# RWKV mixing, quantised linear, spectral long convolution and routed experts

A Trainium2 kernel in raw Bass, and a series of changes to it. Each change is traced through the code, then its result is given.

The kernel runs two blocks of raw engine programs over four chunks of 256 steps for two batches. The first block does the RWKV mixing, the quantised linear layer and the start of the long convolution; the second finishes the convolution and runs the routed experts over eight jobs. For the convolution, PE transforms a chunk half into two PSUM banks with `forward_half`, DVE multiplies it by the taps in `products` through the scratch `tt` and the three-slot buffer `abc`, and PE turns it back with `inverse_half`. The semaphores `fwd_done`, `prod_done`, `Z_ready`, `inv_done` and `gate_done` order these engines by running counts, and `Steps` counts DVE instructions so that DVE can wait for its own results. The second block also passes PE results to ACT through a ring of four PSUM banks whose numbers follow from `order`.

## The inputs

The reference program's inputs, by name, type and shape:

~~~text
L0_attn_hidden: float32 [2, 1024, 128]
L0_attn_Wk: float32 [128, 128]
L0_attn_Wv: float32 [128, 128]
L0_attn_Wr: float32 [128, 128]
L0_attn_Wo: float32 [128, 128]
L0_attn_time_decay: float32 [128]
L0_attn_time_first: float32 [128]
L0_attn_time_mix_key: float32 [128]
L0_attn_time_mix_value: float32 [128]
L0_attn_time_mix_receptance: float32 [128]
L0_ffn_kernel: bfloat16 [128, 128]
L0_ffn_input_scale: float32 [1]
L0_ffn_kernel_scale: float32 [1]
L0_ffn_bias: bfloat16 [128]
L1_attn_W_in: float32 [512, 128]
L1_attn_conv_w: float32 [256, 4]
L1_attn_conv_b: float32 [256]
L1_attn_k_ssm: float32 [256, 512]
L1_attn_D_skip: float32 [256]
L1_attn_W_out: float32 [128, 256]
L1_ffn_w_r1: float32 [128, 32]
L1_ffn_b_r1: float32 [32]
L1_ffn_w_r2: float32 [32, 8]
L1_ffn_b_r2: float32 [8]
L1_ffn_w_h1: float32 [128, 32]
L1_ffn_b_h1: float32 [32]
L1_ffn_w_h2: float32 [32, 1]
L1_ffn_b_h2: float32 [1]
L1_ffn_expert_w1: float32 [8, 256, 64]
L1_ffn_expert_b1: float32 [8, 64]
L1_ffn_expert_w2: float32 [8, 64, 384]
L1_ffn_expert_b2: float32 [8, 384]
L1_ffn_w_s1: float32 [256, 64]
L1_ffn_b_s1: float32 [64]
L1_ffn_w_s2: float32 [64, 384]
L1_ffn_b_s2: float32 [384]
L1_ffn_shared_weight: float32 []
L1_ffn_w_f1: float32 [128, 256]
L1_ffn_b_f1: float32 [256]
L1_ffn_w_f2: float32 [256, 128]
L1_ffn_b_f2: float32 [128]
L1_ffn_integration_weight: float32 [128]
L1_ffn_mu: float32 [128]
~~~

## The kernel

This version passes the check below. Parts that the changes do not touch are left out, as marked.

~~~python
from contextlib import ExitStack
import numpy as np
import concourse.bass as bass
from concourse import mybir
ALU = mybir.AluOpType
ACT = mybir.ActivationFunctionType
F32 = mybir.dt.float32
BF16 = mybir.dt.bfloat16
U32 = mybir.dt.uint32
P = 128
BATCH = 2
SEQ = 1024
WIN = 256
CHUNKS = SEQ // WIN
TOK = BATCH * WIN
TILES = TOK // P
HALVES = WIN // P
INNER = 256
CC = INNER // P
TAPS = 4
KLEN = 512
EXPERTS = 8
HID = 64
PAIRS = EXPERTS * HID // P
CTRL = 3 * P
ROUNDS = 2
RING = 4
LIVE = 3
HU = PAIRS + 1
BETA, GATE, ALPHA = 1, 2, 0
SEATS = (0, 7, 1, 2, 3, 4, 5, 6)
TILES_HM = 2 * PAIRS - 1
RING_HM = 12
JOBS = ((0, 0), (0, 1), (1, 0), (2, 0), (1, 1), (3, 0), (2, 1), (3, 1))
NJ = len(JOBS)
TAIL = ("f1a", "f1b", "h1", "f2", "halt")
SLOTS = 3
RHID = 32
EPS = 1e-5
DT = 0.1
RATIO_TOP = 60.0
# ... lines 42 to 45 left out
V_ALL = 23
W_K, W_V, W_R, W_O = 0, P, 2 * P, 3 * P
W_A = 4 * P
W_IN, W_OUT = 0, 2 * INNER
W_B = W_OUT + CC * P
W_R1, W_H1 = 0, RHID
W_RH = 2 * RHID
# ... lines 53 to 57 left out
W_C = W_E2 + PAIRS * CTRL
R_CONV, R_R2 = 0, INNER
R_ALL = R_R2 + EXPERTS
B_SIN, B_SK, B_SW, B_BH2 = range(4)
B_ALL = 4
C_ID, C_FWD = 0, P
C_INV = C_FWD + HALVES * 2 * WIN
C_EG = C_INV + 4 * WIN
C_E24 = C_EG + PAIRS
C_RANK = C_E24 + 1
C_PM = C_RANK + EXPERTS
C_ALL = C_PM + 3
S_ONE = 0
S_ALL = P
# ... lines 72 to 90 left out
class Steps:
    def __init__(self, eng, sem):
        self.eng, self.sem, self.base, self.n = eng, sem, 0, 0
    def chunk(self, c, per):
        self.base, self.n, self.per = c * per, 0, per
    def go(self, ins):
        ins.then_inc(self.sem, 1)
        self.n += 1
    def wait(self):
        self.eng.wait_ge(self.sem, self.base + self.n)
    def link(self, ins):
        self.go(ins)
        self.wait()
    def end(self):
        assert self.n == self.per, (self.n, self.per)
def variance(dve, steps, y, scratch, var_ready):
    stats, mv, ve, rstd = scratch
    tiles = y.shape[1]
    for j in range(tiles):
        steps.go(dve.bn_stats(stats[:, j, :], y[:, j, :]))
    steps.wait()
    steps.go(dve.memset(ve[:, :], EPS))
    for j in range(tiles):
        steps.go(dve.bn_aggr(mv[:, j, :], stats[:, j, :]))
    steps.wait()
    dve.tensor_tensor(ve[:, :], mv[:, :, 1], ve[:, :], ALU.add).then_inc(var_ready, 1)
def normalise(dve, steps, y, dst, scratch, ready):
# ... lines 118 to 123 left out
    ins.then_inc(ready, 1)
def after(eng, sem, count):
    if not isinstance(count, int) or count > 0:
        eng.wait_ge(sem, count)
def two_layers(nc, x_tok, x_feat, vecs, bias8, rows, bcast, biasE, w_a, w_b, k_time, d_skip, w_c, w64, w32, const, consts, out):
    ds = bass.ds
    with ExitStack() as keep:
        def sb(name, shape, dt=F32, stack=keep):
            return stack.enter_context(nc.sbuf_tensor(name, shape, dt))
        def ps(name, shape, dt=F32, stack=keep):
            return stack.enter_context(nc.psum_tensor(name, shape, dt))
        def sem(name):
            return keep.enter_context(nc.semaphore(name))
        PIECES = BATCH + CC
# ... lines 138 to 171 left out
        SPN = BATCH * INNER
# ... lines 173 to 176 left out
        fwd_done = sem("fwd_done")
        prod_done = sem("prod_done")
        Z_ready = sem("Z_ready")
        inv_done = sem("inv_done")
        gate_done = sem("gate_done")
        out_done = sem("out_done")
        res_read = sem("res_read")
        b_var = sem("b_var")
        b_rstd = sem("b_rstd")
        x3_ready = sem("x3_ready")
        b_steps = sem("b_steps")
        bsteps = Steps(None, b_steps)
        def forward_half(pe, c, e, banks, ahead=0):
            after(pe, prod_done, 2 * c + e - ahead)
            for ri in range(2):
                for kh in range(HALVES):
                    ins = pe.matmul(banks[ri][:, :].rearrange("p (b c) -> p b c", b=BATCH), cst[:, C_FWD + kh * 2 * WIN + (2 * ri + e) * P:][:, 0:P],
                                    xtm[:, c, kh:kh + HALVES + 1:HALVES, :], start=(kh == 0), stop=(kh == HALVES - 1))
            ins.then_inc(fwd_done, 1)
        def inverse_half(pe, c, cc, dst):
            pe.wait_ge(Z_ready, 4 * (c + 1))
            z = abc[:, max(c - 1, 0) % 3, :, :, :]
            for b in range(BATCH):
                for e in range(2):
                    for ri in range(2):
                        at = ri if c == 0 else 1 - ri
                        ins = pe.matmul(dst[:, b * WIN:(b + 1) * WIN], z[:, e, at, b * INNER + cc * P:b * INNER + (cc + 1) * P],
                                        cst[:, C_INV + (2 * ri + e) * WIN:][:, 0:WIN], start=(e == 0 and ri == 0), stop=(e == 1 and ri == 1))
            ins.then_inc(inv_done, 1)
        def project_block(pe, c, dst):
            pe.wait_ge(gate_done, CC * (c + 1))
            for j in range(TILES):
                for cc in range(CC):
                    ins = pe.matmul(dst[:, j * P:(j + 1) * P], ys[:, cc, j * P:(j + 1) * P], wout[:, cc * P:(cc + 1) * P],
                                    start=(cc == 0), stop=(cc == CC - 1))
            ins.then_inc(out_done, 1)
        def products(dve, c, e, banks, between=None):
            s = bsteps
            s.eng = dve
            wide = lambda a: a.rearrange("p (b c) -> p b c", b=BATCH)
            both = lambda a: a.rearrange("p r (b c) -> p r b c", b=BATCH)
            taps = lambda d, ri: spec[:, e, ri, d, :].unsqueeze(1).to_broadcast([P, BATCH, INNER])
            taps2 = lambda d: spec[:, e, :, d, :].unsqueeze(2).to_broadcast([P, 2, BATCH, INNER])
            x2 = lambda a: a.unsqueeze(1).to_broadcast([P, 2, BATCH, INNER])
            xr, xi = wide(banks[0][:, :]), wide(banks[1][:, :])
            now, late, last = abc[:, c % 3, e, :, :], abc[:, (c + 1) % 3, e, :, :], abc[:, (c - 1) % 3, e, :, :]
            dve.wait_ge(fwd_done, 2 * c + e + 1)
            if c == 0:
                s.go(dve.tensor_tensor(both(now), x2(xr), taps2(0), ALU.mult))
            else:
                s.wait()
                s.link(dve.tensor_tensor(both(tt[:, :, :]), x2(xr), taps2(0), ALU.mult))
                s.link(dve.tensor_tensor(now, now, tt[:, :, :], ALU.add))
            s.go(dve.tensor_tensor(wide(tt[:, 0, :]), xi, taps(0, 1), ALU.mult))
            if c < CHUNKS - 1:
                s.link(dve.tensor_tensor(wide(tt[:, 1, :]), xi, taps(0, 0), ALU.mult))
            else:
                dve.tensor_tensor(wide(tt[:, 1, :]), xi, taps(0, 0), ALU.mult).then_inc(prod_done, 1)
                dve.wait_ge(prod_done, 2 * c + e + 1)
                s.wait()
            if c == 0:
                dve.tensor_tensor(now[:, 0, :], now[:, 0, :], tt[:, 0, :], ALU.subtract).then_inc(Z_ready, 1)
                dve.tensor_tensor(now[:, 1, :], now[:, 1, :], tt[:, 1, :], ALU.add).then_inc(Z_ready, 1)
                dve.wait_ge(Z_ready, 2 * (e + 1))
            else:
                s.go(dve.tensor_tensor(now[:, 0, :], now[:, 0, :], tt[:, 0, :], ALU.subtract))
                s.link(dve.tensor_tensor(now[:, 1, :], now[:, 1, :], tt[:, 1, :], ALU.add))
                if between:
                    between()
                    s.wait()
                dve.wait_ge(Z_ready, 4 * c)
                dve.wait_ge(inv_done, CC * c)
                dve.tensor_tensor(last[:, 1, :], now[:, 0, :], last[:, 1, :], ALU.subtract if e == 0 else ALU.add).then_inc(Z_ready, 1)
                dve.tensor_tensor(last[:, 0, :], now[:, 1, :], last[:, 0, :], ALU.add if e == 0 else ALU.subtract).then_inc(Z_ready, 1)
            if c < CHUNKS - 1:
                s.go(dve.tensor_tensor(both(late), x2(xr), taps2(1), ALU.mult))
                s.go(dve.tensor_tensor(wide(tt[:, 0, :]), xi, taps(1, 1), ALU.mult))
                dve.tensor_tensor(wide(tt[:, 1, :]), xi, taps(1, 0), ALU.mult).then_inc(prod_done, 1)
                dve.wait_ge(prod_done, 2 * c + e + 1)
                s.wait()
                s.go(dve.tensor_tensor(late[:, 0, :], late[:, 0, :], tt[:, 0, :], ALU.subtract))
                s.go(dve.tensor_tensor(late[:, 1, :], late[:, 1, :], tt[:, 1, :], ALU.add))
        def gate(dve, c, cc, src):
            dve.wait_ge(inv_done, CC * c + cc + 1)
            dve.tensor_tensor(ys[:, cc, :], src[:, :], zs[:, c, cc, :], ALU.mult).then_inc(gate_done, 1)
# ... lines 262 to 277 left out
        with ExitStack() as st:
# ... lines 279 to 290 left out
            DTD, DOM, DRI, DRK, DSS, DTOP = 0, 1, 4, 5, 6, 7
# ... lines 292 to 377 left out
            def pair(ap2):
                return ap2.rearrange("p (b t) -> p b t", b=BATCH)
# ... lines 380 to 383 left out
            def valid(c):
                return not isinstance(c, int) or 0 <= c < CHUNKS
            def turns(eng, one, ahead=0):
                for c in range(CHUNKS + 2):
                    one(c)
            @block.sync
            def _(sp):
                sp.dma_start(vec[:, :], vecs).then_inc(vec_in, 16)
                sp.dma_start(wa[:, :], w_a).then_inc(vec_in, 16)
                sp.dma_start(k8[:, :], bias8[0:P, :]).then_inc(q_in, 16)
                sp.dma_start(kbias[:, :], bias8[P:P + 1, :].rearrange("a n -> (a n)").partition_broadcast(P)).then_inc(q_in, 16)
                sp.dma_start(bcs[:, :], bcast[0:B_ALL].partition_broadcast(P)).then_inc(q_in, 16)
                sp.dma_start(bconv[:, :], bcast[B_ALL:B_ALL + TAPS * INNER].partition_broadcast(P)).then_inc(q_in, 16)
                sp.dma_start(hT[:, :, 1 + WIN:1 + SEQ], x_feat[:, :, WIN:SEQ]).then_inc(a_in, 16)
                sp.dma_start(wrh[:, :], w_c[:, 0:W_RH]).then_inc(c_in, 16)
                sp.dma_start(ws2[:, :], w64).then_inc(c_in, 16)
                sp.dma_start(w32s[:, :], w32).then_inc(c_in, 16)
                sp.dma_start(wout[:, :], w_b[:, W_OUT:W_B]).then_inc(wout_in, 16)
                sp.wait_ge(wo_done, CHUNKS)
                sp.wait_ge(spec_done, 4)
                sp.dma_start(wc[:, :], w_c[:, W_RH:W_RH + W_C]).then_inc(c_in, 16)
            @block.scalar
            def _(act):
# ... lines 407 to 432 left out
                def one(c):
                    if valid(c):
                        act.wait_ge(kvr_done, c + 1)
                        after(act, rwkv_ready, c)
                        act.activation(vsb[:, :], psv[:, :], ACT.Copy)
                        act.activation(thr[:, :], psr[:, :], ACT.Tanh, scale=0.5).then_inc(kv_copied, 1)
                    if valid(c - 2):
                        act.wait_ge(rstd2, c - 1)
# ... lines 441 to 461 left out
                    if valid(c - 1):
                        act.wait_ge(x1_turned, c)
                        act.activation(xbf[:, :], pst[:, :], ACT.Copy).then_inc(xbf_ready, 1)
                        act.wait_ge(xbf_ready, c)
                        act.activation(q32[:, :], xbf[:, :], ACT.Identity, scale=der[:, DRI:DRI + 1]).then_inc(xs_ready, 1)
                    pieces(c - 2, (1, 2))
                    if valid(c - 1):
                        act.wait_ge(lin_done, c)
                        act.activation(flat(y1b[:, :, :]), psf[:, :], ACT.Identity, scale=der[:, DSS:DSS + 1]).then_inc(y1b_ready, 1)
                    pieces(c - 2, (3,))
                    if c < 2:
# ... lines 473 to 478 left out
            def _(pe):
                def project(c):
                    if valid(c):
                        if c == 1:
                            pe.wait_ge(a_in, 16)
                        after(pe, k_copied, c)
                        pe.matmul(psk[:, :], wmix[:, 0, 0, :], cur(hT, c), start=True, stop=False)
                        pe.matmul(psk[:, :], wmix[:, 1, 0, :], prev(hT, c), start=False, stop=True).then_inc(k_done, 1)
                        after(pe, kv_copied, c)
                        for q, dst in ((1, psv), (2, psr)):
                            pe.matmul(dst[:, :], wmix[:, 0, q, :], cur(hT, c), start=True, stop=False)
                            ins = pe.matmul(dst[:, :], wmix[:, 1, q, :], prev(hT, c), start=False, stop=True)
                        ins.then_inc(kvr_done, 1)
                def pieces(c, some):
                    if valid(c):
                        for n in some:
                            if n == 0:
# ... lines 496 to 498 left out
                                pe.wait_ge(spec_kept, 4)
                            after(pe, piece_kept, c * PIECES + n)
                            project_piece(pe, psp[:, :], n).then_inc(piece_done, 1)
                def one(c):
                    if valid(c - 1):
                        if c == 1:
                            pe.wait_ge(weights_mixed, 7)
                        pe.wait_ge(rwkv_ready, c)
                        after(pe, x1_ready, c - 1)
                        for j in range(TILES):
                            at = (c - 1) * WIN + 1 + j % HALVES * P
                            pe.matmul(pso[:, j * P:(j + 1) * P], hT[:, j // HALVES, at:at + P], ident, start=True, stop=False)
                            ins = pe.matmul(pso[:, j * P:(j + 1) * P], rwkv[:, j * P:(j + 1) * P], wa[:, W_O:W_O + P], start=False, stop=True)
                        ins.then_inc(wo_done, 1)
                    project(c + 1)
                    if c == CHUNKS - 1:
                        pe.wait_ge(kv_copied, CHUNKS)
                        pe.wait_ge(piece_kept, BATCH)
                        forward_half(pe, 0, 0, (psk, psv))
                    if c == CHUNKS + 1:
                        inverse_half(pe, 0, 0, pst)
                        inverse_half(pe, 0, 1, psf)
                    if valid(c - 2):
                        pe.wait_ge(x2_ready, c - 1)
                        after(pe, h2_kept, c - 2)
                        for j in range(TILES):
                            ins = pe.transpose(pst2[:, j * P:(j + 1) * P], xall[:, (c - 2) * TILES + j, :], ident)
                        ins.then_inc(x2_turned, 1)
                    pieces(c - 2, (0,))
                    if c == CHUNKS + 1:
                        pe.wait_ge(wout_in, 16)
                        project_block(pe, 0, psv)
                    if valid(c - 1):
                        pe.wait_ge(x1_ready, c)
                        for j in range(TILES):
                            ins = pe.transpose(pst[:, j * P:(j + 1) * P], x1[:, j, :], ident)
                        ins.then_inc(x1_turned, 1)
                    pieces(c - 2, (1, 2))
                    if c == CHUNKS:
                        forward_half(pe, 0, 1, (psk, psv))
                        forward_half(pe, 1, 0, (psr, pso), 1)
                    if valid(c - 1):
                        pe.wait_ge(xq_ready, c)
                        for j in range(TILES):
                            ins = pe.matmul(psf[:, j * P:(j + 1) * P], xq[:, j * P:(j + 1) * P], kq[:, :], start=True, stop=True)
                        ins.then_inc(lin_done, 1)
                    pieces(c - 2, (3,))
                    if c < 2:
                        if c == 0:
                            pe.wait_ge(consts_in, 5 * 16)
                            pe.wait_ge(taps_ready, 1)
                        for m in (2 * c, 2 * c + 1):
                            after(pe, spec_kept, m)
                            for kh in range(HALVES):
                                ins = pe.matmul(psp[:, :].rearrange("p (d c) -> p d c", d=2), cst[:, C_FWD + kh * 2 * WIN + m * P:][:, 0:P],
# ... lines 554 to 558 left out
                project(0)
                turns(pe, one, ahead=1)
            @block.gpsimd
            def _(pool):
                pool.memset(hT[:, :, 0:1], 0.0).then_inc(columns_set, 1)
                pool.memset(neghalf[:, :], -0.5)
                pool.memset(der[:, DTOP:DTOP + 1], RATIO_TOP)
                pool.memset(mx[:, :, 0:1], -1e38)
                pool.memset(num[:, :, 0:1], 0.0)
                pool.memset(den[:, :, 0:1], 0.0)
                pool.memset(h2T[:, :, 0:TAPS - 1], 0.0).then_inc(columns_set, 1)
                pool.wait_ge(columns_set, 2)
                def factors(scratch, ready):
                    stats, mv, ve, rstd, shift = scratch
                    power.go(pool.tensor_scalar(shift[:, :], mv[:, :, 0], -1.0, None, ALU.mult))
                    power.link(pool.tensor_tensor(rstd[:, :], ve[:, :], neghalf[:, :], ALU.pow))
                    pool.tensor_tensor(shift[:, :], shift[:, :], rstd[:, :], ALU.mult).then_inc(ready, 1)
                def one(c):
                    if valid(c - 1):
                        pool.wait_ge(var1, c)
                        after(pool, x1_ready, c - 1)
                        factors(norms[0], rstd1)
                    if valid(c - 1):
                        pool.wait_ge(var2, c)
                        after(pool, x2_ready, c - 1)
                        factors(norms[1], rstd2)
                power = Steps(pool, power_steps)
                turns(pool, one)
                pool.wait_ge(b_var, 1)
                pool.tensor_tensor(normB[3][:, :], normB[2][:, :], neghalf[:, :], ALU.pow).then_inc(b_rstd, 1)
            REC, MID, END = 6, 13, 10
            @block.vector
            def _(dve):
# ... lines 592 to 594 left out
                for q in range(3):
                    for k, scale in enumerate((vec[:, V_MIX + q:V_MIX + q + 1], der[:, DOM + q:DOM + q + 1])):
                        dve.tensor_scalar(wmix[:, k, q, :], wa[:, q * P:(q + 1) * P], scale, None, ALU.mult).then_inc(weights_mixed, 1)
                dve.tensor_scalar(wa[:, W_O:W_O + P], wa[:, W_O:W_O + P], 0.5, None, ALU.mult).then_inc(weights_mixed, 1)
                def split(src, dst, masks, ready):
                    n, width = src.shape
# ... lines 601 to 613 left out
                def taps():
                    dve.wait_ge(b_in, 3 * 16)
                    dve.tensor_tensor(kt[0:1, 0, :], kt[0:1, 0, :], dskip[:, :], ALU.add).then_inc(taps_ready, 1)
# ... lines 617 to 647 left out
                def output_end(c):
                    rec.wait()
                    rec.link(dve.scalar_tensor_tensor(dn[:, :], thr[:, :], 1.0, dn[:, :], ALU.add, ALU.mult))
                    dve.tensor_tensor(rwkv[:, :], ta[:, :], dn[:, :], ALU.mult).then_inc(rwkv_ready, 1)
                    rec.end()
                def residual_mid(c):
                    mid.chunk(c, MID)
                    dve.wait_ge(wo_done, c + 1)
                    after(dve, rstd1, c)
                    variance(dve, mid, pso[:, :].rearrange("p (j d) -> p j d", j=TILES), norms[0][0:4], var1)
                def rounded(c):
                    dve.wait_ge(xs_ready, c + 1)
                    round_fp8(mid, q32[:, :], xq[:, :], qm[:, :], lambda ins: ins.then_inc(xq_ready, 1))
                    mid.end()
                def residual_end(c):
                    end.chunk(c, END)
                    dve.wait_ge(y1b_ready, c + 1)
                    end.link(dve.tensor_tensor(y2b[:, :, :], y1b[:, :, :], kbias[:, :].unsqueeze(1).to_broadcast([P, TILES, P]), ALU.add))
                    after(dve, x2_ready, c)
                    dve.wait_ge(x1_ready, c + 1)
                    dve.tensor_tensor(y2[:, :, :], x1[:, :, :], y2b[:, :, :], ALU.add).then_inc(y2_ready, 1)
# ... lines 669 to 671 left out
                def one(c):
# ... lines 673 to 688 left out
                        output_end(c)
                        residual_end(c - 1)
                    if c == CHUNKS:
                        products(dve, 0, 0, (psk, psv))
                        rounded(c - 1)
                        split(bef[:, :], be2split[0:3 * EXPERTS, :], cst[:, C_PM:C_PM + 3], late_split)
                        residual_end(c - 1)
                        products(dve, 0, 1, (psk, psv))
                    if c == CHUNKS + 1:
                        def gates():
                            gate(dve, 0, 0, pst)
                            gate(dve, 0, 1, psf)
                        products(dve, 1, 0, (psr, pso), gates)
                        residual(dve, 0, psv)
                        long_norm(dve, 0)
                dve.wait_ge(row_in, 16)
                split(rowf[:, :], rowsplit[:, :], vec[:, V_PM3:V_PM3 + 3], bias_split)
                dve.wait_ge(decay_exp, 1)
                s.link(dve.tensor_scalar(der[:, DTD:DTD + 1], der[:, DTD:DTD + 1], -1.0, None, ALU.mult))
                dve.wait_ge(columns_set, 2)
                turns(dve, one)
        TSW, SW, HSW, NSW, BH2, SWDT = range(6)
        with ExitStack() as s2:
            buf = lambda name, shape, dt=F32: s2.enter_context(nc.sbuf_tensor(name, shape, dt))
# ... lines 713 to 748 left out
            Xb = [s2.enter_context(nc.psum_tensor(f"specbank{i}", [P, 512], F32)) for i in range(2)]
            Yb = [s2.enter_context(nc.psum_tensor(f"timebank{i}", [P, 512], F32)) for i in range(2)]
            ring = [s2.enter_context(nc.psum_tensor(f"ring{i}", [P, 512], F32)) for i in range(RING)]
            S = {n: sem("m_" + n) for n in (
                "scal_set sw_tanh ident_cast picked gap_ready tg_ready full kept hm_ready xn_ready "
                "refined y_turned c_var c_rstd out_ready out_sent oh_ready biases_doubled steps").split()}
            block = s2.enter_context(nc.Block())
            def order(turn, route_hidden, logits, spread, hidden, pair, shared, tail, forward, inverse, project_out, turn_back):
                def hiddens(j):
                    for e in range(HU):
                        hidden(j, e)
                def beta(j):
                    pair(j, BETA)
                    shared(j, BETA, GATE)
                def alpha(j):
                    pair(j, ALPHA)
                    shared(j, ALPHA)
                def whole_tail(j):
                    for what in TAIL:
                        tail(j, what)
                turn(0)
                route_hidden(0)
                hiddens(0)
                logits(0)
                forward(1, 1)
                spread(0)
                beta(0)
                pair(0, GATE)
                inverse(1, 0)
                tail(0, "f1a")
                tail(0, "f1b")
                inverse(1, 1)
                tail(0, "h1")
                tail(0, "f2")
                project_out(1)
                tail(0, "halt")
                forward(2, 0)
                hiddens(1)
                turn(1)
                route_hidden(1)
                beta(1)
                logits(1)
                alpha(1)
                forward(2, 1)
                spread(1)
                hiddens(2)
# ... lines 795 to 803 left out
                tail(1, "halt")
                forward(3, 0)
                turn(2)
                route_hidden(2)
                turn_back(1)
                hiddens(3)
                logits(2)
                pair(2, GATE)
                spread(2)
                whole_tail(2)
                beta(3)
                forward(3, 1)
                hiddens(4)
                pair(3, GATE)
# ... lines 818 to 854 left out
                def spread(c):
                    for k in range(4):
                        count("spread", c, k)
                def pair(j, part):
                    count("ctl", j, 1, part)
                    count("ctl", j, 2, part)
# ... lines 861 to 867 left out
            N = numbers()
# ... lines 869 to 878 left out
            MIXED = PAIRS - 1
            @block.sync
            def _(sp):
                sp.dma_start(be2split[HID:HID + 3 * EXPERTS, :], be2split[0:3 * EXPERTS, :]).then_inc(S["biases_doubled"], 16)
                for j, (c, rnd) in enumerate(JOBS):
                    if rnd == 0:
                        continue
                    sp.wait_ge(S["out_ready"], rounds_done(j) + 1)
                    for b in range(BATCH):
                        sp.dma_start(out[b, c * WIN:(c + 1) * WIN, :].rearrange("(h p) d -> p h d", p=P),
                                     xall[:, c * TILES + b * HALVES:c * TILES + (b + 1) * HALVES, :]).then_inc(S["out_sent"], 16)
                sp.wait_ge(S["out_sent"], CHUNKS * BATCH * 16)
            @block.gpsimd
            def _(pool):
                def pow_long(c):
                    pool.wait_ge(b_var, c + 1)
                    pool.tensor_tensor(normB[3][:, :], normB[2][:, :], neghalf[:, :], ALU.pow).then_inc(b_rstd, 1)
                def pow_last(k):
                    pool.wait_ge(S["c_var"], k + 1)
                    pool.tensor_tensor(normC[3][:, :], normC[2][:, :], neghalf[:, :], ALU.pow).then_inc(S["c_rstd"], 1)
                pow_long(1)
                pow_long(2)
                pow_last(0)
                pow_long(3)
                for k in range(1, CHUNKS):
                    pow_last(k)
            @block.tensor
            def _(pe):
                turned_back = [0]
                inverses = [1]
                def bank(n):
                    after(pe, S["kept"], n - RING)
                    return ring[n % RING]
                def turn(c):
                    dst = bank(N["turn", c])
                    pe.wait_ge(x3_ready, c + 1)
                    for q in range(TILES):
                        ins = pe.transpose(dst[:, q * P:(q + 1) * P], xall[:, c * TILES + q, :], ident)
                    ins.then_inc(S["full"], 1)
                def route_hidden(c):
                    dst = bank(N["route", c])
                    pe.wait_ge(S["kept"], N["turn", c])
                    pe.matmul(dst[0:RHID, :], wrh[:, W_R1:W_R1 + RHID], x3T(c), start=True, stop=True).then_inc(S["full"], 1)
                def logits(c):
                    dst = bank(N["logits", c])
                    pe.wait_ge(S["kept"], N["route", c])
                    for q in range(TILES):
                        at = dst[:, q * EXPERTS:(q + 1) * EXPERTS]
                        pe.matmul(at, g1[:, q * P:(q + 1) * P], w32s[:, 0:EXPERTS], start=True, stop=False)
                        ins = pe.matmul(at, ones3, rowsplit[:, R_R2:R_ALL], start=False, stop=True)
                    ins.then_inc(S["full"], 1)
# ... lines 930 to 952 left out
                    dst = bank(N["hid", j, e])
                    ins = pe.matmul(dst[:, :], wc[:, at:at + P], x3T(c) if rnd == 0 else xs(c), start=True, stop=(rnd == 0))
                    if rnd == 1:
                        ins = pe.matmul(dst[:, :], wc[:, at + more:at + more + P], vs(c), start=False, stop=True)
                    ins.then_inc(S["full"], 1)
                def pair(j, part):
                    c, rnd = JOBS[j]
                    first, second = bank(N["ctl", j, 1, part]), bank(N["ctl", j, 2, part])
                    cols = slice(part * P, (part + 1) * P)
                    if j == 0:
                        pe.wait_ge(S["biases_doubled"], 16)
                    pe.wait_ge(S["oh_ready"], c + 1)
                    pe.matmul(first[:, :], be2split[0:3 * EXPERTS, cols], ohT[0:3 * EXPERTS, c % 2, :], start=True, stop=False)
                    pe.matmul(second[:, :], be2split[HID:HID + 3 * EXPERTS, cols], ohT[HID:HID + 3 * EXPERTS, c % 2, :], start=True, stop=False)
                    pe.wait_ge(S["hm_ready"], TILES_HM * j + 1)
                    for dst, lo in ((first, 0), (second, HID)):
                        pe.matmul(dst[:, :], wc[lo:lo + HID, W_E2 + part * P:W_E2 + (part + 1) * P], hm[lo:lo + HID, seat(j, MIXED), :], start=False, stop=False)
                    for dst, made in ((first, 0), (second, PAIRS)):
                        for g in range(1, PAIRS):
                            pe.wait_ge(S["hm_ready"], TILES_HM * j + g + (1 if made == 0 else PAIRS))
                            at = W_E2 + g * CTRL + part * P
                            ins = pe.matmul(dst[:, :], wc[:, at:at + P], hm[:, seat(j, made + g - 1), :], start=False, stop=(g == PAIRS - 1))
                        ins.then_inc(S["full"], 1)
# ... lines 976 to 981 left out
                def tail(j, what):
                    dst = bank(N["tail", j, what])
                    if what == "f1a":
                        pe.wait_ge(S["xn_ready"], j + 1)
                        ins = pe.matmul(dst[:, :], wc[:, W_F1:W_F1 + P], xn[:, :], start=True, stop=True)
                    elif what == "f1b":
                        ins = pe.matmul(dst[:, :], wc[:, W_F1 + P:W_F1 + 2 * P], xn[:, :], start=True, stop=True)
                    elif what == "h1":
                        ins = pe.matmul(dst[0:RHID, :], wrh[:, W_H1:W_H1 + RHID], xn[:, :], start=True, stop=True)
                    elif what == "f2":
                        pe.wait_ge(S["kept"], N["tail", j, "f1b"])
                        pe.matmul(dst[:, :], wc[:, W_F2:W_F2 + P], hf[:, 0, :], start=True, stop=False)
                        ins = pe.matmul(dst[:, :], wc[:, W_F2 + P:W_F2 + 2 * P], hf[:, 1, :], start=False, stop=True)
                    else:
                        pe.wait_ge(S["kept"], N["tail", j, "h1"])
                        ins = pe.matmul(dst[:, :], w32s[:, EXPERTS:EXPERTS + P], hh[:, :], start=True, stop=True)
                    ins.then_inc(S["full"], 1)
                def forward(c, e):
                    forward_half(pe, c, e, Xb)
                def inverse(c, cc):
                    if cc == 0:
                        pe.wait_ge(res_read, c)
                        inverses[0] += 1
                    else:
                        pe.wait_ge(gate_done, CC * c)
                        after(pe, S["out_ready"], turned_back[0])
                    inverse_half(pe, c, cc, Yb[cc])
                def project_out(c):
                    project_block(pe, c, Yb[0])
                def turn_back(j):
                    pe.wait_ge(S["refined"], j + 1)
                    pe.wait_ge(gate_done, CC * inverses[0])
                    after(pe, S["out_ready"], turned_back[0])
                    turned_back[0] += 1
                    for q in range(TILES):
                        ins = pe.transpose(Yb[1][:, q * P:(q + 1) * P], base[:, q * P:(q + 1) * P], ident)
                    ins.then_inc(S["y_turned"], 1)
                pe.wait_ge(c_in, 4 * 16)
                pe.wait_ge(S["ident_cast"], 1)
                order(turn, route_hidden, logits, spread, hidden, pair, shared, tail, forward, inverse, project_out, turn_back)
            @block.scalar
            def _(act):
                def bank(n):
                    act.wait_ge(S["full"], n)
                    return ring[n % RING]
                def turn(c):
                    src = bank(N["turn", c])
                    act.activation(x3T(c), src[:, :], ACT.Copy).then_inc(S["kept"], 1)
                def route_hidden(c):
                    src = bank(N["route", c])
                    act.activation(g1[:, :], src[0:RHID, :], ACT.Gelu, bias=vec[0:RHID, V_BR1:V_BR1 + 1]).then_inc(S["kept"], 1)
                def logits(c):
                    src = bank(N["logits", c])
                    after(act, S["picked"], c)
                    act.activation(lg[:, :, :].rearrange("p j e -> p (j e)"), src[:, 0:TILES * EXPERTS], ACT.Copy).then_inc(S["kept"], 1)
                def spread(c):
                    act.wait_ge(S["gap_ready"], c + 1)
                    act.activation(tg[c % 2][:, :], gap[c % 2][:, :], ACT.Tanh, scale=0.5).then_inc(S["tg_ready"], 1)
                    for k in range(2):
                        src = bank(N["spread", c, k])
                        act.activation(idx(c)[:, k, :], src[:, :], ACT.Copy).then_inc(S["kept"], 1)
                    if c >= 2:
                        act.wait_ge(S["hm_ready"], TILES_HM * JOBS.index((c - 2, 1)) + 1)
                    src = bank(N["spread", c, 2])
                    act.activation(idxm[:, c % 2, :], src[:, :], ACT.Copy).then_inc(S["kept"], 1)
                    act.wait_ge(S["scal_set"], 1)
                    if c >= LIVE:
                        act.wait_ge(S["xn_ready"], JOBS.index((c - LIVE, 1)) + 1)
                    src = bank(N["spread", c, 3])
                    act.activation(cpair[:, 0, c % LIVE, :], src[:, :], ACT.Identity, scale=scal[:, HSW:HSW + 1], bias=scal[:, HSW:HSW + 1])
                    act.activation(cpair[:, 1, c % LIVE, :], src[:, :], ACT.Identity, scale=scal[:, NSW:NSW + 1], bias=scal[:, HSW:HSW + 1]).then_inc(S["kept"], 1)
                def hidden(j, e):
# ... lines 1054 to 1058 left out
                    else:
                        if e == 1:
                            after(act, S["hm_ready"], TILES_HM * j)
                        act.activation(h[:, e - 1, :], src[:, :], ACT.Gelu, bias=vec[:, V_BE1 + e - 1:V_BE1 + e]).then_inc(S["kept"], 1)
                def experts(j, slot, part):
                    p = j % 2
                    if (slot, part) == (1, BETA):
                        after(act, S["xn_ready"], j - 1)
                    if (slot, part) == (1, ALPHA):
                        after(act, S["xn_ready"], earlier(j, 1))
# ... lines 1069 to 1074 left out
                def pair(j, part):
                    experts(j, 1, part)
                    experts(j, 2, part)
# ... lines 1078 to 1087 left out
                def tail(j, what):
                    src = bank(N["tail", j, what])
                    if what in ("f1a", "f1b"):
                        q = int(what == "f1b")
                        act.activation(hf[:, q, :], src[:, :], ACT.Gelu, bias=vec[:, V_BF1 + q:V_BF1 + q + 1]).then_inc(S["kept"], 1)
                    elif what == "h1":
                        act.activation(hh[:, :], src[0:RHID, :], ACT.Gelu, bias=vec[0:RHID, V_BH1:V_BH1 + 1]).then_inc(S["kept"], 1)
                    elif what == "f2":
                        after(act, S["refined"], j)
                        act.activation(f2e[:, :], src[:, :], ACT.Identity, scale=iwh[:, 0:1], bias=iwh[:, 1:2]).then_inc(S["kept"], 1)
                    else:
                        act.activation(hl[:, :], src[:, :], ACT.Tanh, scale=0.5, bias=scal[:, BH2:BH2 + 1]).then_inc(S["kept"], 1)
# ... lines 1100 to 1104 left out
            def _(dve):
                s = Steps(dve, S["steps"])
                def pick(c):
                    dve.wait_ge(S["kept"], N["logits", c])
                    for q in range(TILES):
                        s.go(dve.max(top[:, q, :], lg[:, q, :]))
                    s.wait()
                    s.go(dve.tensor_tensor(gap[c % 2][:, :], top[:, :, 0], top[:, :, 1], ALU.subtract))
                    rank = cst[:, C_RANK:C_RANK + EXPERTS].unsqueeze(1).to_broadcast([P, TILES, EXPERTS])
# ... lines 1114 to 1126 left out
                def choices(c):
                    dve.wait_ge(S["kept"], N["spread", c, 2])
                    if c >= 2:
                        dve.wait_ge(S["full"], last_of(JOBS.index((c - 2, 1)), 2))
                    dve.tensor_scalar(ohT[:, c % 2, :], idxm[:, c % 2, :], cst[:, C_E24:C_E24 + 1], None, ALU.is_equal).then_inc(S["oh_ready"], 1)
                def mask(j, g, picked, k):
                    n = TILES_HM * j + k - RING_HM
# ... lines 1134 to 1138 left out
                def masks_early(j):
                    c = JOBS[j][0]
                    mask(j, 0, idxm[:, c % 2, :], MIXED)
                    for g in range(1, PAIRS):
                        mask(j, g, idx(c)[:, 0, :], g - 1)
                    mask(j, 1, idx(c)[:, 1, :], PAIRS)
                def masks_late(j):
                    for g in range(2, PAIRS):
                        mask(j, g, idx(JOBS[j][0])[:, 1, :], PAIRS + g - 1)
# ... lines 1148 to 1182 left out
                def post_gate(j):
                    sp, gp = sps[j % 2], gts[j % 2]
                    s.wait()
                    dve.wait_ge(S["kept"], N["ctl", j, 1, GATE])
                    s.link(dve.scalar_tensor_tensor(gp[:, 1, :], gp[:, 1, :], 1.0, sp[:, 1, :], ALU.add, ALU.mult))
# ... lines 1188 to 1210 left out
                dve.tensor_copy(identb[:, :], ident).then_inc(S["ident_cast"], 1)
                s.go(dve.tensor_scalar(half[:, :], vec[:, V_BS2:V_BS2 + 3], 0.5, None, ALU.mult))
                s.link(dve.tensor_scalar(iwh[:, 0:1], vec[:, V_IW:V_IW + 1], 0.5, None, ALU.mult))
                s.go(dve.tensor_tensor(iwh[:, 1:2], vec[:, V_BF2:V_BF2 + 1], iwh[:, 0:1], ALU.mult))
                s.go(dve.tensor_scalar(scal[:, BH2:BH2 + 1], bcs[:, B_BH2:B_BH2 + 1], 0.5, None, ALU.mult))
                dve.wait_ge(S["sw_tanh"], 1)
                s.go(dve.tensor_scalar(scal[:, SW:SW + 1], scal[:, TSW:TSW + 1], 0.5, 0.5, ALU.mult, ALU.add))
                s.go(dve.tensor_scalar(scal[:, HSW:HSW + 1], scal[:, TSW:TSW + 1], -0.25, 0.25, ALU.mult, ALU.add))
                s.go(dve.tensor_scalar(scal[:, SWDT:SWDT + 1], scal[:, TSW:TSW + 1], 0.25 * DT, 0.25 * DT, ALU.mult, ALU.add))
                dve.tensor_scalar(scal[:, NSW:NSW + 1], scal[:, TSW:TSW + 1], 0.25, -0.25, ALU.mult, ALU.add).then_inc(S["scal_set"], 1)
                pick(0)
                choices(0)
                masks_early(0)
                masks_late(0)
                products(dve, 1, 1, Xb)
                post_beta(0)
                post_gate(0)
                post_last(0)
                gate(dve, 1, 0, Yb[0])
                gate(dve, 1, 1, Yb[1])
                residual(dve, 1, Yb[0])
                refine(0)
                long_norm(dve, 1)
                masks_early(1)
                masks_late(1)
                products(dve, 2, 0, Xb)
                pick(1)
                post_beta(1)
                products(dve, 2, 1, Xb)
                post_alpha(1)
                start_base(1)
# ... lines 1242 to 1245 left out
                post_last(1)
                gate(dve, 2, 0, Yb[0])
                gate(dve, 2, 1, Yb[1])
                post_beta(2)
                residual(dve, 2, Yb[0])
                long_norm(dve, 2)
                refine(1)
                products(dve, 3, 0, Xb)
                pick(2)
                post_gate(2)
# ... lines 1256 to 1265 left out
                post_last(3)
                products(dve, 3, 1, Xb)
                post_beta(4)
                refine(3)
# ... lines 1270 to 1305 left out
_ARGS = ("x_tok", "x_feat", "vecs", "bias8", "rows", "bcast", "biasE", "w_a", "w_b", "k_time", "d_skip", "w_c", "w64", "w32", "const", "consts")
# ... lines 1307 to 1333 left out
def kernel(**inputs):
# ... lines 1335 to 1339 left out
    for name in _ARGS:
        a = np.ascontiguousarray(placed[name])
        arrays[f"in_{name}"] = a
        args.append(nc.dram_tensor(f"in_{name}", a.shape, mybir.dt.from_np(a.dtype), kind="ExternalInput").ap())
    args.append(nc.dram_tensor("out", (BATCH, SEQ, P), F32, kind="ExternalOutput").ap())
# ... lines 1345 to 1348 left out
~~~

## The check

Each version is built for the chip and then run in the instruction-level simulator with its race detector on. The run must end, and the outputs must be finite and agree with the reference within bounds. A version can fail by a data race (a PSUM bank conflict among them), a semaphore race, a deadlock, NaN or inf, wrong values, a read of memory that it has not written, or a refusal by the build. The simulator fills memory that was never written with NaN and refuses most reads of bytes that still belong to an earlier tile.

## Change 1, to the kernel above

~~~diff
--- before.py
+++ after.py
@@ -210,7 +210,7 @@
                     ins = pe.matmul(dst[:, j * P:(j + 1) * P], ys[:, cc, j * P:(j + 1) * P], wout[:, cc * P:(cc + 1) * P],
                                     start=(cc == 0), stop=(cc == CC - 1))
             ins.then_inc(out_done, 1)
-        def products(dve, c, e, banks, between=None):
+        def products(dve, c, e, banks):
             s = bsteps
             s.eng = dve
             wide = lambda a: a.rearrange("p (b c) -> p b c", b=BATCH)
@@ -224,7 +224,6 @@
             if c == 0:
                 s.go(dve.tensor_tensor(both(now), x2(xr), taps2(0), ALU.mult))
             else:
-                s.wait()
                 s.link(dve.tensor_tensor(both(tt[:, :, :]), x2(xr), taps2(0), ALU.mult))
                 s.link(dve.tensor_tensor(now, now, tt[:, :, :], ALU.add))
             s.go(dve.tensor_tensor(wide(tt[:, 0, :]), xi, taps(0, 1), ALU.mult))
@@ -241,9 +240,6 @@
             else:
                 s.go(dve.tensor_tensor(now[:, 0, :], now[:, 0, :], tt[:, 0, :], ALU.subtract))
                 s.link(dve.tensor_tensor(now[:, 1, :], now[:, 1, :], tt[:, 1, :], ALU.add))
-                if between:
-                    between()
-                    s.wait()
                 dve.wait_ge(Z_ready, 4 * c)
                 dve.wait_ge(inv_done, CC * c)
                 dve.tensor_tensor(last[:, 1, :], now[:, 0, :], last[:, 1, :], ALU.subtract if e == 0 else ALU.add).then_inc(Z_ready, 1)
@@ -516,7 +512,7 @@
                         pe.wait_ge(piece_kept, BATCH)
                         forward_half(pe, 0, 0, (psk, psv))
                     if c == CHUNKS + 1:
-                        inverse_half(pe, 0, 0, pst)
+                        inverse_half(pe, 0, 0, psr)
                         inverse_half(pe, 0, 1, psf)
                     if valid(c - 2):
                         pe.wait_ge(x2_ready, c - 1)
@@ -536,7 +532,6 @@
                     pieces(c - 2, (1, 2))
                     if c == CHUNKS:
                         forward_half(pe, 0, 1, (psk, psv))
-                        forward_half(pe, 1, 0, (psr, pso), 1)
                     if valid(c - 1):
                         pe.wait_ge(xq_ready, c)
                         for j in range(TILES):
@@ -695,10 +690,8 @@
                         residual_end(c - 1)
                         products(dve, 0, 1, (psk, psv))
                     if c == CHUNKS + 1:
-                        def gates():
-                            gate(dve, 0, 0, pst)
-                            gate(dve, 0, 1, psf)
-                        products(dve, 1, 0, (psr, pso), gates)
+                        gate(dve, 0, 0, psr)
+                        gate(dve, 0, 1, psf)
                         residual(dve, 0, psv)
                         long_norm(dve, 0)
                 dve.wait_ge(row_in, 16)
@@ -768,11 +761,12 @@
                         tail(j, what)
                 turn(0)
                 route_hidden(0)
+                forward(1, 0)
+                logits(0)
                 hiddens(0)
-                logits(0)
-                forward(1, 1)
                 spread(0)
                 beta(0)
+                forward(1, 1)
                 pair(0, GATE)
                 inverse(1, 0)
                 tail(0, "f1a")
@@ -959,8 +953,6 @@
                     c, rnd = JOBS[j]
                     first, second = bank(N["ctl", j, 1, part]), bank(N["ctl", j, 2, part])
                     cols = slice(part * P, (part + 1) * P)
-                    if j == 0:
-                        pe.wait_ge(S["biases_doubled"], 16)
                     pe.wait_ge(S["oh_ready"], c + 1)
                     pe.matmul(first[:, :], be2split[0:3 * EXPERTS, cols], ohT[0:3 * EXPERTS, c % 2, :], start=True, stop=False)
                     pe.matmul(second[:, :], be2split[HID:HID + 3 * EXPERTS, cols], ohT[HID:HID + 3 * EXPERTS, c % 2, :], start=True, stop=False)
@@ -1018,6 +1010,7 @@
                     ins.then_inc(S["y_turned"], 1)
                 pe.wait_ge(c_in, 4 * 16)
                 pe.wait_ge(S["ident_cast"], 1)
+                pe.wait_ge(S["biases_doubled"], 16)
                 order(turn, route_hidden, logits, spread, hidden, pair, shared, tail, forward, inverse, project_out, turn_back)
             @block.scalar
             def _(act):
@@ -1219,6 +1212,7 @@
                 s.go(dve.tensor_scalar(scal[:, SWDT:SWDT + 1], scal[:, TSW:TSW + 1], 0.25 * DT, 0.25 * DT, ALU.mult, ALU.add))
                 dve.tensor_scalar(scal[:, NSW:NSW + 1], scal[:, TSW:TSW + 1], 0.25, -0.25, ALU.mult, ALU.add).then_inc(S["scal_set"], 1)
                 pick(0)
+                products(dve, 1, 0, Xb)
                 choices(0)
                 masks_early(0)
                 masks_late(0)
~~~

The change moves `products` for chunk 1, half 0 into the second phase on `Xb`, drops its `between` hook and opening `s.wait()`, redirects one inverse to `psr`, reorders `forward` and `logits`, and hoists the `biases_doubled` wait. Two things are to be checked: whether each `tt` overwrite in `products` follows the previous call's reads, and whether `fwd_done` and `prod_done` counts match the new `forward` order.

For chunks after the first, `products` opens by writing `tt`, last read by the previous call's two `late` updates where it makes them. Before (1, 0), `pick(0)` waits for its own `dve.max` instructions, and the Trainium skill, "PSUM — Partial Sum Buffer", makes the VectorE queue strict FIFO. Before (1, 1), `fwd_done` 4 comes from PE after `pair(0, BETA)` waited for `oh_ready`, raised by `choices(0)` behind the updates. `post_gate(0)` links before (2, 0), and `pick(1)` waits before (2, 1). Before (3, 0), `residual(dve, 2, Yb[0])` takes in `project_out(2)`, held until `gate_done` 6. Chunk 3 has no `late` updates, and its last `tt` reads end in `s.link`.

The first block leaves both counts at 2. `forward(1, 0)` asks `prod_done` 2 and makes `fwd_done` 3, which `products(dve, 1, 0, Xb)` asks. That call's last bank read makes `prod_done` 3 for `forward(1, 1)`, which makes `fwd_done` 4 for (1, 1). `choices(0)` and the masks that `beta(0)` needs follow (1, 0), whose transform stands ahead of `beta(0)`, so no circle forms. The redirected inverse overwrites `psr` behind PE's wait for `kv_copied` at `CHUNKS`, which ACT raises with its last read of `psr`.

Verdict: it passes the check.

Result: the version passed the check.

## Change 2, on top of change 1

This one passes the check and is taken as given; some later changes start from it.

~~~diff
--- before.py
+++ after.py
@@ -186,8 +186,8 @@
         x3_ready = sem("x3_ready")
         b_steps = sem("b_steps")
         bsteps = Steps(None, b_steps)
-        def forward_half(pe, c, e, banks, ahead=0):
-            after(pe, prod_done, 2 * c + e - ahead)
+        def forward_half(pe, c, e, banks):
+            after(pe, prod_done, 2 * c + e)
             for ri in range(2):
                 for kh in range(HALVES):
                     ins = pe.matmul(banks[ri][:, :].rearrange("p (b c) -> p b c", b=BATCH), cst[:, C_FWD + kh * 2 * WIN + (2 * ri + e) * P:][:, 0:P],
@@ -224,6 +224,7 @@
             if c == 0:
                 s.go(dve.tensor_tensor(both(now), x2(xr), taps2(0), ALU.mult))
             else:
+                s.wait()
                 s.link(dve.tensor_tensor(both(tt[:, :, :]), x2(xr), taps2(0), ALU.mult))
                 s.link(dve.tensor_tensor(now, now, tt[:, :, :], ALU.add))
             s.go(dve.tensor_tensor(wide(tt[:, 0, :]), xi, taps(0, 1), ALU.mult))
~~~

## Change 3, on top of change 2

~~~diff
--- before.py
+++ after.py
@@ -224,7 +224,6 @@
             if c == 0:
                 s.go(dve.tensor_tensor(both(now), x2(xr), taps2(0), ALU.mult))
             else:
-                s.wait()
                 s.link(dve.tensor_tensor(both(tt[:, :, :]), x2(xr), taps2(0), ALU.mult))
                 s.link(dve.tensor_tensor(now, now, tt[:, :, :], ALU.add))
             s.go(dve.tensor_tensor(wide(tt[:, 0, :]), xi, taps(0, 1), ALU.mult))
~~~

The change removes the `s.wait()` that precedes the first `tt` write in `products` for chunks after the first. Two things are to be checked: whether the previous call's final updates of `late`, which read `tt`, are ordered before that write, and whether the `abc` slot used as `now` is complete when the second `s.link` adds `tt` to it.

The last `tt` reads of a call before chunk 3 are in the updates of `late[:, 0, :]` and `late[:, 1, :]`, issued by `s.go`. A later DVE instruction known to be complete covers them, as the DVE queue is strict FIFO. Before (1, 0), `pick(0)` waits for its `dve.max` instructions. Before (1, 1), `fwd_done` 4 comes from `forward(1, 1)`, which PE reaches after `pair(0, BETA)` waited for `oh_ready`; `choices(0)` raises that behind the updates. `post_gate(0)` holds an `s.link` before (2, 0), and `pick(1)` waits before (2, 1). Before (3, 0), `residual(dve, 2, Yb[0])` takes in `project_out(2)`, which needs `gate_done` 6 from gates issued after (2, 1). (3, 0) makes no `late` updates, and `s.link` covers its last `tt` reads.

`now` for chunks 1, 2 and 3 is slot 1, 2 and 0 of `abc`, the `late` slot of the chunk before. The first `s.link` waits until `b_steps` equals every step counted so far, and that count includes those `late` updates. The second `s.link` issues only then, so it adds `tt` to a complete slot.

Verdict: it passes the check.

Result: the version passed the check.

## Change 4, on top of change 2

~~~diff
--- before.py
+++ after.py
@@ -210,7 +210,7 @@
                     ins = pe.matmul(dst[:, j * P:(j + 1) * P], ys[:, cc, j * P:(j + 1) * P], wout[:, cc * P:(cc + 1) * P],
                                     start=(cc == 0), stop=(cc == CC - 1))
             ins.then_inc(out_done, 1)
-        def products(dve, c, e, banks):
+        def products(dve, c, e, banks, between=None):
             s = bsteps
             s.eng = dve
             wide = lambda a: a.rearrange("p (b c) -> p b c", b=BATCH)
@@ -224,7 +224,6 @@
             if c == 0:
                 s.go(dve.tensor_tensor(both(now), x2(xr), taps2(0), ALU.mult))
             else:
-                s.wait()
                 s.link(dve.tensor_tensor(both(tt[:, :, :]), x2(xr), taps2(0), ALU.mult))
                 s.link(dve.tensor_tensor(now, now, tt[:, :, :], ALU.add))
             s.go(dve.tensor_tensor(wide(tt[:, 0, :]), xi, taps(0, 1), ALU.mult))
~~~

The change gives `products` a `between=None` parameter that its body does not use, and removes the `s.wait()` before the first `tt` write for chunks after the first. Two things are to be checked: whether that `tt` write is ordered after the previous call's `late` updates that read `tt`, and whether every `products` call keeps its behaviour with the added parameter left unread.

With the line gone, (1, 0) to (3, 1) each write `tt` after only the `fwd_done` wait inside the call. For (1, 0), DVE has already waited in `pick(0)` on instructions queued behind the `late` updates of (0, 1). For (1, 1), `fwd_done` 4 needs PE past `pair(0, BETA)` and so past `oh_ready`, which `choices(0)` raises behind (1, 0). `post_gate(0)` separates (1, 1) from (2, 0) by a link, and `pick(1)` separates (2, 0) from (2, 1) by its wait. `residual(dve, 2, Yb[0])` depends on `gate_done` 6, raised behind (2, 1), before (3, 0) starts. (3, 0) skips the `late` branch, and `s.link` on `now[:, 1, :]` finishes its `tt` reads before (3, 1). DVE works its queue in strict order, so each of these waits covers the earlier reads.

`between` has the default `None` and stands last. The calls give four positional values, `dve`, `c`, `e` and the banks, and `gate(dve, 0, 0, psr)` and `gate(dve, 0, 1, psf)` stand outside `products`. Binding `None` to the fifth name emits no instruction, so each call issues the same sequence apart from the dropped wait.

Verdict: it passes the check.

Result: the version passed the check.

## Change 5, to the kernel above

~~~diff
--- before.py
+++ after.py
@@ -224,7 +224,6 @@
             if c == 0:
                 s.go(dve.tensor_tensor(both(now), x2(xr), taps2(0), ALU.mult))
             else:
-                s.wait()
                 s.link(dve.tensor_tensor(both(tt[:, :, :]), x2(xr), taps2(0), ALU.mult))
                 s.link(dve.tensor_tensor(now, now, tt[:, :, :], ALU.add))
             s.go(dve.tensor_tensor(wide(tt[:, 0, :]), xi, taps(0, 1), ALU.mult))
~~~

The change removes the `s.wait()` before the first `tt` write in `products` for chunks after the first, leaving the `between` hook and its wait in place. Two things are to be checked: whether the `now` slot of `abc` is complete before `tt` is added to it, and whether the first `tt` write is ordered after the previous call's `late` updates that read `tt`.

For (1, 0), `now` is slot 1 of `abc` at half 0, written by the `late` updates of (0, 0). The first `s.link` waits for the whole `b_steps` count so far, which includes those updates, and only then does the second `s.link` add `tt` to `now`. The slot is complete.

For `tt`, count the steps. Each chunk 0 call makes seven, so (0, 1) makes steps 8 to 14. Its closing `s.wait()` asks 12, and its two `late` updates, steps 13 and 14, then read `tt`. The next call, `products(dve, 1, 0, (psr, pso), gates)`, waits for `fwd_done` 3 and writes both halves of `tt`. That transform has `ahead` 1 and asks `prod_done` 1, raised by (0, 0), so `fwd_done` 3 proves nothing about steps 13 and 14.

The removed line asked for 14. The Trainium skill, "VectorE: DVE Perf Modes", calls the drain between two operations a start-to-start gap and not a data-visibility fence. The `tt` write is therefore unordered against the read in `late[:, 0, :]`.

Verdict: it fails with a data race.

Result: the version failed with a data race.

~~~text
RaceCondition: Single-core race (core 0)
WRITE(tt) without proper synchronization with prior op READ(tt) which is DVE instruction #229, but this WRITE is only synchronized with DVE instructions through #228.
Prior Instruction I-1007 : DVE TensorTensor wait:S[b_steps]>=12 out=[dt.float32@abc_set+3072:[[6144, 128], [1, 512]]] in=[dt.float32@abc_set+3072:[[6144, 128], [1, 512]], dt.float32@tt_set:[[1024, 128], [1, 512]]] op=AluOpType.subtract  update:S[b_steps]++1
Current Instruction I-1010 : DVE TensorTensor wait:S[fwd_done]>=3 out=[dt.float32@tt_set:[[1024, 128], [1, 1024]]] in=[dt.float32@bankA2_set:[[512, 128], [0, 2], [1, 512]], dt.float32@spec_set:[[2048, 128], [512, 2], [0, 2], [1, 256]]] op=AluOpType.mult  update:S[b_steps]++1
~~~

## Change 6, on top of change 2

~~~diff
--- before.py
+++ after.py
@@ -224,7 +224,6 @@
             if c == 0:
                 s.go(dve.tensor_tensor(both(now), x2(xr), taps2(0), ALU.mult))
             else:
-                s.wait()
                 s.link(dve.tensor_tensor(both(tt[:, :, :]), x2(xr), taps2(0), ALU.mult))
                 s.link(dve.tensor_tensor(now, now, tt[:, :, :], ALU.add))
             s.go(dve.tensor_tensor(wide(tt[:, 0, :]), xi, taps(0, 1), ALU.mult))
@@ -954,6 +953,8 @@
                     c, rnd = JOBS[j]
                     first, second = bank(N["ctl", j, 1, part]), bank(N["ctl", j, 2, part])
                     cols = slice(part * P, (part + 1) * P)
+                    if j == 0:
+                        pe.wait_ge(S["biases_doubled"], 16)
                     pe.wait_ge(S["oh_ready"], c + 1)
                     pe.matmul(first[:, :], be2split[0:3 * EXPERTS, cols], ohT[0:3 * EXPERTS, c % 2, :], start=True, stop=False)
                     pe.matmul(second[:, :], be2split[HID:HID + 3 * EXPERTS, cols], ohT[HID:HID + 3 * EXPERTS, c % 2, :], start=True, stop=False)
~~~

The change removes the `s.wait()` before the first `tt` write in `products` for chunks after the first, and adds a `biases_doubled` wait to `pair` for job 0 beside the one before `order`. Two things are to be checked: whether the second `biases_doubled` wait can always be satisfied, and whether the `tt` write is ordered after the previous call's `late` updates that read `tt`.

The first instruction of the second block's `sync` program is the DMA that raises `biases_doubled` to 16, and it stands behind no wait in that program. PE waits for 16 before `order`, and now again in `pair` when `j == 0`. `wait_ge` compares and takes nothing away, so a count that has reached 16 satisfies `pair(0, BETA)` and `pair(0, GATE)` as well. Neither wait can hold PE for good.

The `tt` write follows the `late` updates of the call before. Ahead of (1, 0), `pick(0)` waits on `dve.max` instructions queued later than (0, 1), and the DVE queue is strict FIFO. Ahead of (1, 1), `fwd_done` 4 needs PE past `oh_ready` in `pair(0, BETA)`, raised by `choices(0)` after (1, 0). `post_gate(0)` links before (2, 0), and `pick(1)` waits before (2, 1). Ahead of (3, 0), `residual(dve, 2, Yb[0])` takes in a `project_block` held until `gate_done` 6, raised after (2, 1). (3, 0) makes no `late` updates, and its `s.link` ends its `tt` reads before (3, 1).

Verdict: it passes the check.

Result: the version passed the check.
